# A change to a kernel

A Trainium2 kernel in Tile for eight cores. Each change is traced through the code before it is run; then its result is given, and at the end why.

## The reference

~~~python
import numpy as np
import jax
import jax.numpy as jnp
def _softmax(x, axis=-1):
    return jax.nn.softmax(x, axis=axis)
def _gelu(x):
    return jax.nn.gelu(x, approximate=True)
def _silu(x):
    return jax.nn.silu(x)
def _sigmoid(x):
    return jax.nn.sigmoid(x)
def _layernorm(x, axis=-1, eps=1e-05):
    m = jnp.mean(x, axis=axis, keepdims=True)
    v = jnp.var(x, axis=axis, keepdims=True)
    return (x - m) / jnp.sqrt(v + eps)
def _scatter_add(tgt, idx, src, axis=0):
    return tgt.at[idx].add(src)
def _segment_sum(src, seg, n):
    return jax.ops.segment_sum(src, seg, n)
kernel_name = 'mk_adj_resnorm_d2_adj_r2_9cea06'
def setup_float32(seed: int=0):
    np.random.seed(seed)
    _w = jnp.asarray
    def _rec_inputs():
        import jax
        import jax.numpy as jnp
        _gk = jax.random.key(0)
        x = -9.806e-05 + 1 * jax.random.normal(jax.random.fold_in(_gk, 1), (4096, 128), jnp.float32)
        _w = (1.0 + jnp.arange(4096, dtype=jnp.float32)) ** (-0.5)
        _w = _w / _w.mean()
        _pij = jnp.clip(0.000976562 * _w[:, None] * _w[None, :], 0.0, 1.0)
        _a = jax.random.uniform(jax.random.fold_in(_gk, 2), (4096, 4096)) < _pij
        _a = jnp.logical_or(_a, jnp.eye(4096, dtype=bool))
        _af = _a.astype(jnp.float32)
        _af = _af * jax.random.uniform(jax.random.fold_in(_gk, 3), (4096, 4096), jnp.float32, 0.05, 1)
        adj = _af
        return (x, adj)
    x, adj = _rec_inputs()
    def _L0_gnn_setup():
        import jax, jax.numpy as jnp
        import numpy as np
        def _lap_mul(A, x):
            d = 1.0 / jnp.sqrt(jnp.sum(A, axis=-1))
            return d[:, None] * (A @ (d[:, None] * x))
        key = jax.random.key(0)
        k1, k2, k3, k4, k5, k6 = jax.random.split(key, 6)
        N, D_IN, D_OUT = (2048, 128, 128)
        x = jax.random.normal(k1, (N, D_IN), dtype=jnp.float32)
        A = jax.random.uniform(k2, (N, N), dtype=jnp.float32)
        s1 = 1.0 / np.sqrt(D_IN)
        W1 = jax.random.uniform(k3, (D_IN, D_OUT), minval=-s1, maxval=s1, dtype=jnp.float32)
        b1 = jax.random.uniform(k4, (D_OUT,), minval=-s1, maxval=s1, dtype=jnp.float32)
        W2 = jax.random.uniform(k5, (D_IN, D_OUT), minval=-s1, maxval=s1, dtype=jnp.float32)
        b2 = jax.random.uniform(k6, (D_OUT,), minval=-s1, maxval=s1, dtype=jnp.float32)
        return {'x': x, 'A': A, 'W1': W1, 'b1': b1, 'W2': W2, 'b2': b2, 'sigma': 1, 'k': 4}
    _L0_gnn_all = _L0_gnn_setup()
    _L0_gnn_in = {k: v for k, v in _L0_gnn_all.items() if k in ('W1', 'b1', 'W2', 'b2')}
    del _L0_gnn_all
    def _L1_gnn_setup():
        import jax, jax.numpy as jnp
        import numpy as np
        N = 4096
        D = 128
        key = jax.random.key(0)
        kx, ka, kw1, kw2 = jax.random.split(key, 4)
        x = jax.random.normal(kx, (N, D), dtype=jnp.float32)
        A = jax.random.uniform(ka, (N, N), dtype=jnp.float32)
        s = 0.05
        W1 = jax.random.normal(kw1, (D, D), dtype=jnp.float32) * s
        b1 = jnp.zeros((D,), dtype=jnp.float32)
        W2 = jax.random.normal(kw2, (D, D), dtype=jnp.float32) * s
        b2 = jnp.zeros((D,), dtype=jnp.float32)
        return {'x': x, 'A': A, 'W1': W1, 'b1': b1, 'W2': W2, 'b2': b2}
    _L1_gnn_all = _L1_gnn_setup()
    _L1_gnn_in = {k: v for k, v in _L1_gnn_all.items() if k in ('W1', 'b1', 'W2', 'b2')}
    del _L1_gnn_all
    return {'x': x, 'adj': adj, 'L0_gnn_W1': _L0_gnn_in['W1'], 'L0_gnn_b1': _L0_gnn_in['b1'], 'L0_gnn_W2': _L0_gnn_in['W2'], 'L0_gnn_b2': _L0_gnn_in['b2'], 'L1_gnn_W1': _L1_gnn_in['W1'], 'L1_gnn_b1': _L1_gnn_in['b1'], 'L1_gnn_W2': _L1_gnn_in['W2'], 'L1_gnn_b2': _L1_gnn_in['b2']}
def reference_float32(x, adj, L0_gnn_W1, L0_gnn_b1, L0_gnn_W2, L0_gnn_b2, L1_gnn_W1, L1_gnn_b1, L1_gnn_W2, L1_gnn_b2):
    import jax
    import jax.numpy as jnp
    def _L0_gnn_ref(x, A, W1, b1, W2, b2, sigma, k):
        import jax, jax.numpy as jnp
        import numpy as np
        def _lap_mul(A, x):
            d = 1.0 / jnp.sqrt(jnp.sum(A, axis=-1))
            return d[:, None] * (A @ (d[:, None] * x))
        z = _lap_mul(A, x) @ W1 + b1
        z = jax.nn.leaky_relu(z, negative_slope=0.1)
        sq = jnp.sum(z * z, axis=-1)
        d2 = sq[:, None] + sq[None, :] - 2.0 * (z @ z.T)
        d2 = jnp.maximum(d2, 0.0)
        S = jnp.sqrt(d2 + 1e-10)
        S = jnp.exp(-S / (2.0 * sigma))
        order = jnp.argsort(-S, axis=-1)
        ranks = jnp.argsort(order, axis=-1)
        S = jnp.where(ranks < k, S, 0.0)
        A2 = S + A
        out = _lap_mul(A2, x) @ W2 + b2
        return out
    def _L1_gnn_ref(x, A, W1, b1, W2, b2):
        import jax, jax.numpy as jnp
        import numpy as np
        N = 4096
        D = 128
        h = jax.nn.relu(jnp.matmul(A, jnp.matmul(x, W1)) + b1)
        h = jax.nn.relu(jnp.matmul(A, jnp.matmul(h, W2)) + b2)
        return h
    x = _layernorm(x + _L0_gnn_ref(x, adj, L0_gnn_W1, L0_gnn_b1, L0_gnn_W2, L0_gnn_b2, 1, 4), axis=-1)
    x = _layernorm(x + _L1_gnn_ref(x, adj, L1_gnn_W1, L1_gnn_b1, L1_gnn_W2, L1_gnn_b2), axis=-1)
    return x
_drawn_inputs = setup_float32
def setup_float32(seed=0):
    import zlib
    import numpy as np
    out = dict(_drawn_inputs(seed))
    spreads = {'L1_gnn_b1': (0.0, 0.1), 'L1_gnn_b2': (0.0, 0.1)}
    factors = {}
    for name, (base, spread) in spreads.items():
        noise = np.random.default_rng([zlib.crc32(name.encode()), seed]).standard_normal(out[name].shape)
        drawn = base * np.exp(spread * noise) if base else spread * noise
        out[name] = jnp.asarray(drawn.astype(out[name].dtype))
    for name, factor in factors.items():
        out[name] = (out[name] * factor).astype(out[name].dtype)
    return out
def setup_inputs():
    return {k: jnp.asarray(v).astype(jnp.bfloat16) for k, v in setup_float32(0).items()}
def reference(**inputs):
    out = reference_float32(**{k: v.astype(jnp.float32) for k, v in inputs.items()})
    return jax.tree.map(lambda v: v.astype(jnp.bfloat16), out)
~~~

## The kernel

This version passes the check below.

~~~python
from concourse import mybir, bass
F32 = mybir.dt.float32
BF = mybir.dt.bfloat16
F16 = mybir.dt.float16
I32 = mybir.dt.int32
U32 = mybir.dt.uint32
ACTF = mybir.ActivationFunctionType
ALU = mybir.AluOpType
AX = mybir.AxisListType
BETA = 2.0 ** -10
def input_shard_spec():
    s = (("core_a", "core_b", "hbm"), None)
    return {"x": s, "adj": s}
def kernel(tc, ins, outs):
    nc = tc.nc
    out = outs[0]
    te, ve, se, ge = nc.tensor, nc.vector, nc.scalar, nc.gpsimd
    with tc.sbuf_pool(name="sb", bufs=1) as sb, tc.psum_pool(name="ps", bufs=1) as pp, tc.tile_pool(
        name="dr", bufs=1, space=bass.MemoryType.DRAM
    ) as dr:
        A = sb.tile([128, 3, 4096], BF, name="A")
        AT = sb.tile([128, 8, 4, 512], BF, name="AT")
        xs = sb.tile([128, 4, 128], BF, name="xs")
        wts = {k: sb.tile([128, 128], BF, name=k) for k in ("L0_gnn_W1", "L0_gnn_W2", "L1_gnn_W1", "L1_gnn_W2")}
        Y1 = sb.tile([128, 4, 8, 128], F16, name="Y1")
        Z = sb.tile([128, 4, 8, 128], F16, name="Z")
        R = sb.tile([128, 8, 4, 128], BF, name="R")
        Y2 = sb.tile([128, 4, 8, 129], BF, name="Y2")
        X1 = sb.tile([128, 4, 8, 128], BF, name="X1")
        H2 = sb.tile([128, 4, 8, 128], BF, name="H2")
        FIN = sb.tile([128, 8, 4, 128], BF, name="FIN")
        T = dr.tile([4096, 128], BF, name="T")
        K = [sb.tile([128, 4, 1024], F32, name="K%d" % i) for i in range(2)]
        with tc.collective(
            replica_groups=[list(range(8))],
            shared_outs=[Y1[:], Z[:], R[:], Y2[:], X1[:], H2[:], FIN[:], T[:]],
            sems=29,
        ) as cc, tc.manual_schedule():
            sems = list(cc.sems)
            def bcast(dst, src, pat, acq=None):
                s = sems.pop(0)
                inc = cc.remote_dma_broadcast_einops(dst, src, remote_sem=s, repeat=pat)
                cc.wait_inc(s, inc, acquire=[dst if acq is None else acq])
            def big(dt=F32, n=1024):
                return pp.tile([128, n], dt, name="big", tag="big", bufs=2)
            def misc(dt=F32, n=512):
                return pp.tile([128, n], dt, name="misc", tag="misc", bufs=2)
            def acc():
                return pp.tile([128, 512], F32, name="acc", tag="acc", bufs=2)
            xv = ins["x"][:, :].rearrange("(p t) f -> p t f", p=128)
            av = ins["adj"][:, :].rearrange("(p t) j -> p t j", p=128)
            se.preload_act_table_set("natural_log_exp_and_others")
            se.dma_start(out=xs[:], in_=xv)
            brow = {k: sb.tile([1, 128], BF, name=k + "r") for k in ("L0_gnn_b1", "L0_gnn_b2", "L1_gnn_b2")}
            b1c0 = sb.tile([128, 1], BF, name="b1c0")
            for k in ("L0_gnn_W1", "L0_gnn_W2"):
                se.dma_start(out=wts[k][:], in_=ins[k][:, :])
            for k in brow:
                se.dma_start(out=brow[k][:], in_=ins[k][:].unsqueeze(0))
            pieces = [(t, h * 2048, 2048) for t in range(3) for h in range(2)] + [(3, q * 1024, 1024) for q in range(4)]
            def At(t):
                return A[:, 1 if t == 3 else t, :]
            for t, c0, n in pieces[:6]:
                nc.sync.dma_start(out=At(t)[:, c0:c0 + n], in_=av[:, t, c0:c0 + n])
            def load_last():
                for t, c0, n in pieces[6:]:
                    nc.sync.dma_start(out=At(t)[:, c0:c0 + n], in_=av[:, t, c0:c0 + n])
                nc.sync.dma_start(out=b1c0[:], in_=ins["L1_gnn_b1"][:].unsqueeze(1))
                for k in ("L1_gnn_W1", "L1_gnn_W2"):
                    nc.sync.dma_start(out=wts[k][:], in_=ins[k][:, :])
            zero = sb.tile([128, 512], BF, name="zero")
            ve.memset(zero[:], 0.0)
            onesb = sb.tile([128, 128], BF, name="onesb")
            ve.memset(onesb[:], 1.0)
            def warm(n):
                junkp = misc()
                for _ in range(n):
                    te.matmul(junkp[:], lhsT=zero[:, 0:128], rhs=zero[:], start=True, stop=True)
            warm(9)
            dif = sb.tile([128, 128], I32, name="dif")
            ge.iota(dif[:], pattern=[[1, 128]], base=0, channel_multiplier=-1)
            idb = sb.tile([128, 128], BF, name="idb")
            ve.tensor_scalar(idb[:], dif[:], 0.0, None, ALU.is_equal)
            idh = sb.tile([128, 128], F16, name="idh")
            ve.tensor_copy(out=idh[:], in_=idb[:])
            negb = sb.tile([128, 128], BF, name="negb")
            ve.memset(negb[:], -1.0)
            ve.memset(R[:], 0.0)
            eps5 = sb.tile([128, 1], F32, name="eps5")
            ve.memset(eps5[:], 1e-5)
            ion = sb.tile([128, 128], I32, name="ion")
            ge.iota(ion[:], pattern=[[1, 128]], base=0, channel_multiplier=0)
            ionb = sb.tile([128, 128], BF, name="ionb")
            ioh = sb.tile([128, 32], I32, name="ioh")
            ge.iota(ioh[:], pattern=[[1, 4], [512, 8]], base=0, channel_multiplier=0)
            iohf = sb.tile([128, 32], F32, name="iohf")
            for i in range(2):
                ge.iota(K[i][:].rearrange("p a b -> p (a b)").bitcast(U32), pattern=[[1, 4], [512, 8], [4, 128]], base=0,
                        channel_multiplier=0)
            xT = sb.tile([128, 512], BF, name="xT")
            xw1 = sb.tile([128, 4, 128], F32, name="xw1")
            xw2 = sb.tile([128, 4, 129], BF, name="xw2")
            xb = sb.tile([128, 4, 128], F32, name="xb")
            b1bc = sb.tile([128, 128], F32, name="b1bc")
            b1c = sb.tile([128, 1], F32, name="b1c")
            b2k = sb.tile([128, 128], BF, name="b2k")
            def xside1():
                m = misc(BF, 1024)
                for t in range(4):
                    te.transpose(m[:, t * 128:(t + 1) * 128], xs[:, t, :], idb[:])
                ve.tensor_copy(out=xT[:], in_=m[:, 0:512])
            def xside2():
                m = misc()
                for t in range(4):
                    te.matmul(m[:, t * 128:(t + 1) * 128], lhsT=xT[:, t * 128:(t + 1) * 128], rhs=wts["L0_gnn_W1"][:],
                              start=(t == 0), stop=(t == 3), skip_group_check=True)
                ve.tensor_copy(out=xw1[:].rearrange("p t f -> p (t f)"), in_=m[:])
                m = misc()
                for t in range(4):
                    te.matmul(m[:, t * 128:(t + 1) * 128], lhsT=xT[:, t * 128:(t + 1) * 128], rhs=wts["L0_gnn_W2"][:],
                              start=(t == 0), stop=(t == 3), skip_group_check=True)
                ve.tensor_copy(out=xw2[:, :, 0:128], in_=m[:].rearrange("p (t f) -> p t f", t=4))
                ve.memset(xw2[:, :, 128], 1.0)
            def xside3():
                m = misc()
                for i, k in enumerate(("L0_gnn_b1", "L0_gnn_b2", "L1_gnn_b2")):
                    te.matmul(m[:, i * 128:(i + 1) * 128], lhsT=onesb[0:1, :], rhs=brow[k][:], start=(i == 0),
                              stop=(i == 2), skip_group_check=True)
                ve.tensor_copy(out=b1bc[:], in_=m[:, 0:128])
                for t in range(4):
                    ve.tensor_tensor(xb[:, t, :], m[:, 128:256], xs[:, t, :], ALU.add)
                ve.tensor_scalar(b2k[:], m[:, 256:384], 1.0 / 128, None, ALU.mult)
                ve.tensor_copy(out=ionb[:], in_=ion[:])
                ve.tensor_copy(out=iohf[:], in_=ioh[:])
            deg = sb.tile([128, 4], F32, name="deg")
            degp = sb.tile([128, 3, 2], F32, name="degp")
            ld = sb.tile([128, 4], F32, name="ld")
            d = sb.tile([128, 4], F32, name="d")
            y1 = sb.tile([128, 4, 128], F16, name="y1")
            def piece(t, c0, n):
                if t < 3:
                    junk = sb.tile([128, 2048], BF, name="junk", tag="junk", bufs=1)
                    se.activation(out=junk[:], in_=At(t)[:, c0:c0 + n], func=ACTF.Copy,
                                  accum_out=degp[:, t, c0 // 2048:c0 // 2048 + 1])
                ptt = big(BF, 2048)
                for g in range(n // 1024):
                    pt = ptt[:, g * 1024:(g + 1) * 1024]
                    r0 = c0 // 512 + 2 * g
                    for q in range(8):
                        r, tj = r0 + q // 4, q % 4
                        te.transpose(pt[:, q * 128:(q + 1) * 128], At(t)[:, r * 512 + tj:r * 512 + 512:4], idb[:])
                    def evac(eng, a, m):
                        o = AT[:, r0 + a:r0 + a + m, :, t * 128:(t + 1) * 128]
                        i = pt[:, a * 512:(a + m) * 512].rearrange("p (a b c) -> p a b c", a=m, b=4)
                        if eng is se:
                            se.activation(out=o, in_=i, func=ACTF.Copy)
                        else:
                            ve.tensor_copy(out=o, in_=i)
                    if r0 == 6 and t == 3:
                        evac(ve, 0, 1)
                        evac(se, 1, 1)
                    else:
                        evac(ve, 0, 2)
            def degree(t):
                if t < 3:
                    se.activation(out=ld[:, t:t + 1], in_=degp[:, t, 0:1], func=ACTF.Ln, bias=degp[:, t, 1:2])
                else:
                    pd = misc()
                    for r in range(8):
                        for tj in range(4):
                            te.matmul(pd[:, 0:1], lhsT=AT[:, r, tj, t * 128:(t + 1) * 128], rhs=onesb[:, 0:1],
                                      start=(r == 0 and tj == 0), stop=(r == 7 and tj == 3))
                    se.activation(out=ld[:, t:t + 1], in_=pd[:, 0:1], func=ACTF.Ln)
                se.activation(out=d[:, t:t + 1], in_=ld[:, t:t + 1], func=ACTF.Exp, scale=-0.5)
                se.activation(out=y1[:, t, :], in_=xw1[:, t, :], func=ACTF.Copy, scale=d[:, t:t + 1])
                bcast(Y1[:, t, :, :], y1[:, t, :], "R p f -> S p R f")
                if t < 3:
                    ge.tensor_tensor(deg[:, t:t + 1], degp[:, t, 0:1], degp[:, t, 1:2], ALU.add)
                else:
                    ve.tensor_copy(out=deg[:, t:t + 1], in_=pd[:, 0:1])
            a1 = [acc(), acc()]
            def reg(a, t):
                return a[t % 2][:, (t // 2) * 128:(t // 2 + 1) * 128]
            def lap(a, Y, t, tj, start=False, stop=False):
                for r in range(8):
                    te.matmul(a(t), lhsT=AT[:, r, tj, t * 128:(t + 1) * 128],
                              rhs=Y[:, tj, r, 0:128], start=start and r == 0, stop=stop and r == 7,
                              skip_group_check=True)
            def lap1(t, tj):
                lap(lambda t: reg(a1, t), Y1, t, tj, start=(tj == 0 and t < 2), stop=(tj == 3))
            piece(*pieces[0])
            xside1()
            piece(*pieces[1])
            xside2()
            degree(0)
            piece(*pieces[2])
            xside3()
            piece(*pieces[3])
            load_last()
            degree(1)
            piece(*pieces[4])
            piece(*pieces[5])
            degree(2)
            lap1(0, 0)
            lap1(1, 0)
            for i in range(6, 10):
                piece(*pieces[i])
            lap1(2, 0)
            degree(3)
            bcast(T[:, :].rearrange("(r p t) f -> r p t f", r=8, t=4), xw2[:, :, 0:128], "R p t f -> S R p t f", T[:, :])
            ve.tensor_copy(out=b1c[:], in_=b1c0[:])
            lap1(3, 0)
            for tj in range(1, 3):
                for t in range(4):
                    lap1(t, tj)
            zv = sb.tile([128, 4, 128], F32, name="zv")
            zn = sb.tile([128, 4, 128], F16, name="zn")
            zT = sb.tile([128, 4, 128], F16, name="zT")
            z2 = sb.tile([128, 4, 128], F16, name="z2")
            sq = sb.tile([128, 4], F32, name="sq")
            hm = sb.tile([128, 4, 3], BF, name="hm")
            r1 = sb.tile([128, 4], F32, name="r1")
            rT = sb.tile([3, 4, 128], BF, name="rT")
            cs = sb.tile([128, 4], F32, name="cs")
            al = sb.tile([128, 4], F32, name="al")
            nb = sb.tile([128, 4], F32, name="nb")
            ncs = sb.tile([128, 4], F32, name="ncs")
            def z_v(t):
                c = slice(t, t + 1)
                ve.scalar_tensor_tensor(zv[:, t, :], reg(a1, t), d[:, c], b1bc[:], ALU.mult, ALU.add)
            def z_n(t):
                ve.scalar_tensor_tensor(zn[:, t, :], zv[:, t, :], 0.1, zv[:, t, :], ALU.mult, ALU.max)
                junk = sb.tile([128, 128], F32, name="zsq", tag="zsq", bufs=2)
                se.activation(out=junk[:], in_=zn[:, t, :], func=ACTF.Square, accum_out=sq[:, t:t + 1])
            def z_t(t):
                zp[t] = misc(F16, 1024)
                te.transpose(zp[t][:, 0:128], zn[:, t, :], idh[:])
            def z_s(t):
                ve.tensor_copy(out=zT[:, t, :], in_=zp[t][:, 0:128])
                se.activation(out=z2[:, t, :], in_=zp[t][:, 0:128], func=ACTF.Copy, scale=2.0)
                bcast(Z[:, t, :, :], zT[:, t, :], "R p c -> S p R c")
            def sq_split(a, b):
                c = slice(a, b)
                ve.tensor_copy(out=hm[:, c, 0], in_=sq[:, c])
                ve.tensor_tensor(r1[:, c], sq[:, c], hm[:, c, 0], ALU.subtract)
                ve.tensor_copy(out=hm[:, c, 1], in_=r1[:, c])
                ve.tensor_tensor(hm[:, c, 2], r1[:, c], hm[:, c, 1], ALU.subtract)
            def sq_send(a, b):
                pr = misc(BF, 1024)
                for t in range(a, b):
                    te.transpose(pr[0:3, t * 128:(t + 1) * 128], hm[:, t, :], idb[:])
                ve.tensor_copy(out=rT[:, a:b, :].rearrange("p a b -> p (a b)"), in_=pr[0:3, a * 128:b * 128])
                bcast(R[0:3, :, a:b, :], rT[:, a:b, :], "R p t c -> S p R t c")
            def key_scale(a, b):
                c = slice(a, b)
                ve.tensor_scalar(cs[:, c], sq[:, c], mu[:], 1e-18, ALU.add, ALU.add)
                ve.reciprocal(al[:, c], cs[:, c])
                ge.tensor_scalar(ncs[:, c], cs[:, c], -1.0, None, ALU.mult)
                ve.scalar_tensor_tensor(nb[:, c], al[:, c], -1.0, sq[:, c], ALU.mult, ALU.mult)
                ve.tensor_scalar(nb[:, c], nb[:, c], -BETA, None, ALU.add)
            zp = {}
            mu = sb.tile([128, 1], F32, name="mu")
            mj = sb.tile([128, 4], F32, name="mj")
            lap1(0, 3)
            z_v(0)
            lap1(1, 3)
            z_n(0)
            z_v(1)
            z_n(1)
            lap1(2, 3)
            z_t(0)
            z_s(0)
            z_v(2)
            z_n(2)
            lap1(3, 3)
            z_t(1)
            z_s(1)
            z_v(3)
            z_t(2)
            z_n(3)
            z_s(2)
            z_t(3)
            sq_split(0, 3)
            z_s(3)
            sq_send(0, 3)
            pm = misc()
            te.matmul(pm[:, 0:3], lhsT=onesb[:], rhs=hm[:, 0:3, 0], start=True, stop=True)
            se.activation(out=mj[:, 0:3], in_=pm[:, 0:3], func=ACTF.Copy, accum_out=mu[:], scale=1.0 / (384 * 16))
            key_scale(0, 3)
            sq_split(3, 4)
            key_scale(3, 4)
            xg = A[:, 0, 0:2048].rearrange("p (a b c) -> p a b c", a=4, b=4)
            oh = A[:, 0, 2048:4096].rearrange("p (a b c) -> p a b c", a=4, b=4)
            eh = sb.tile([128, 16, 32], BF, name="eh")
            d2 = sb.tile([128, 4], F32, name="d2")
            S = sb.tile([128, 4, 4], F32, name="S")
            y2 = sb.tile([128, 4, 129], BF, name="y2")
            vv, v8 = {}, {}
            lab = sb.tile([128, 16], U32, name="lab")
            lp = sb.tile([128, 16], U32, name="lp")
            lh = sb.tile([128, 16], U32, name="lh")
            lpf = sb.tile([128, 16], F32, name="lpf")
            lhf = sb.tile([128, 16], F32, name="lhf")
            s1 = sb.tile([128, 4, 4], F32, name="s1")
            ls = sb.tile([128, 4, 4], F32, name="ls")
            sr = sb.tile([128, 4, 4], F32, name="sr")
            ss = sb.tile([128, 4], F32, name="ss")
            l2 = sb.tile([128, 4], F32, name="l2")
            noh = A[:, 2, 0:2048].rearrange("p (a b) -> p a b", a=16)
            def gram(t, tj):
                k16 = K[t % 2][:].rearrange("p a b -> p (a b)").bitcast(F16)
                g = big()
                for e in range(2):
                    te.matmul(g[:, e * 512:(e + 1) * 512], lhsT=z2[:, t, :],
                              rhs=Z[:, tj, 4 * e:4 * e + 4, :].rearrange("p a b -> p (a b)"), start=True, stop=False)
                for e in range(2):
                    te.matmul(g[:, e * 512:(e + 1) * 512], lhsT=negb[:], rhs=R[:, 4 * e:4 * e + 4, tj, :], start=False,
                              stop=True)
                se.activation(out=k16[:, tj * 2048 + 1:(tj + 1) * 2048:2], in_=g[:], func=ACTF.Identity,
                              bias=nb[:, t:t + 1], scale=al[:, t:t + 1])
                if tj == 0:
                    vv[t] = sb.tile([128, 4, 8], F32, name="vv", tag="vv", bufs=2)
                ve.max(out=vv[t][:, tj, :], in_=K[t % 2][:, tj, :])
                if tj == 3:
                    v8[t] = sb.tile([128, 8], F32, name="v8", tag="v8", bufs=2)
                    ve.max(out=v8[t][:], in_=vv[t][:].rearrange("p a b -> p (a b)"))
            def post_v8(t):
                c = slice(t, t + 1)
                ve.tensor_scalar(s1[:, t, :], v8[t][:].bitcast(F16)[:, 1:8:2], BETA, ncs[:, c], ALU.add, ALU.mult)
                ve.tensor_scalar(lab[:, 4 * t:4 * t + 4], v8[t][:].bitcast(U32)[:, 0:4], 0xFFF, None, ALU.bitwise_and)
                ve.tensor_scalar(s1[:, t, :], s1[:, t, :], 0.0, 1e-10, ALU.max, ALU.add)
            def gather(t, ks=range(4)):
                for k in ks:
                    ge.indirect_dma_start(out=xg[:, t, k, :], out_offset=None, in_=T[:, :],
                                          in_offset=bass.IndirectOffsetOnAxis(ap=lab[:, 4 * t + k:4 * t + k + 1], axis=0))
            def pa(t, i):
                c = slice(t, t + 1)
                if i == 0:
                    se.activation(out=ls[:, t, :], in_=s1[:, t, :], func=ACTF.Ln)
                elif i == 1:
                    se.activation(out=sr[:, t, :], in_=ls[:, t, :], func=ACTF.Exp, scale=0.5)
                elif i == 2:
                    se.activation(out=S[:, t, :], in_=sr[:, t, :], func=ACTF.Exp, scale=-0.5, accum_out=ss[:, c])
                elif i == 3:
                    se.activation(out=l2[:, c], in_=ss[:, c], func=ACTF.Ln, bias=deg[:, c])
                elif i == 4:
                    se.activation(out=d2[:, c], in_=l2[:, c], func=ACTF.Exp, scale=-0.5)
            def send_y2(t, eng):
                if eng is se:
                    se.activation(out=y2[:, t, :], in_=xw2[:, t, :], func=ACTF.Copy, scale=d2[:, t:t + 1])
                else:
                    eng.tensor_scalar(y2[:, t, :], xw2[:, t, :], d2[:, t:t + 1], None, ALU.mult)
                bcast(Y2[:, t, :, :], y2[:, t, :], "R p f -> S p R f")
            a2 = [acc(), acc()]
            todo2 = [(tj, t, r) for tj in range(3) for t in range(4) for r in range(8)]
            def lap2(n):
                for tj, t, r in todo2[:n]:
                    te.matmul(reg(a2, t), lhsT=AT[:, r, tj, t * 128:(t + 1) * 128], rhs=Y2[:, tj, r, 0:128],
                              start=(tj == 0 and r == 0 and t < 2), stop=False, skip_group_check=True)
                del todo2[:n]
            for t in range(4):
                for c in range(4):
                    gram(t, c)
                    if t == 0 and c == 0:
                        sq_send(3, 4)
                    if t and c == 0:
                        post_v8(t - 1)
                    if t > 1 and c == 0:
                        pa(t - 2, 3)
                        pa(t - 2, 4)
                        send_y2(t - 2, ge)
                    if t and c:
                        pa(t - 1, c - 1)
                    if t and c == 1:
                        gather(t - 1, range(3 if t == 3 else 4))
                    if (t, c) >= (2, 3):
                        lap2(5)
            pa(2, 3)
            pa(2, 4)
            send_y2(2, se)
            gather(2, range(3, 4))
            post_v8(3)
            for i in range(5):
                pa(3, i)
            gather(3, range(1))
            send_y2(3, se)
            gather(3, range(1, 4))
            lap2(64 - 25)
            ve.tensor_scalar(lp[:], lab[:], 2, 127, ALU.logical_shift_right, ALU.bitwise_and)
            ve.tensor_scalar(lh[:], lab[:], 0xE03, None, ALU.bitwise_and)
            ve.tensor_copy(out=lpf[:], in_=lp[:])
            ve.tensor_copy(out=lhf[:], in_=lh[:])
            def one_hot(t, eng):
                for q in range(4 * t, 4 * t + 4):
                    ve.tensor_scalar(noh[:, q, :], ionb[:], lpf[:, q:q + 1], None, ALU.is_equal)
                m = misc(BF, 1024)
                for k in range(4):
                    te.transpose(m[:, k * 128:(k + 1) * 128], noh[:, 4 * t + k, :], idb[:])
                o = oh[:, t, :, :].rearrange("p k i -> p (k i)")
                if eng is se:
                    se.activation(out=o, in_=m[:, 0:512], func=ACTF.Copy)
                else:
                    ve.tensor_copy(out=o, in_=m[:, 0:512])
            one_hot(0, se)
            one_hot(1, se)
            lap2(16)
            one_hot(2, se)
            one_hot(3, se)
            lap2(16)
            ve.tensor_tensor(eh[:], iohf[:].unsqueeze(1).broadcast_to([128, 16, 32]),
                             lhf[:].unsqueeze(2).broadcast_to([128, 16, 32]), ALU.is_equal)
            ve.tensor_tensor(eh[:], eh[:], S[:].rearrange("p t k -> p (t k)").unsqueeze(2).broadcast_to([128, 16, 32]),
                             ALU.mult)
            wm = sb.tile([128, 16, 32], BF, name="wm")
            w = sb.tile([128, 16], F32, name="w")
            ml = misc()
            for q in range(16):
                te.matmul(ml[:, q * 32:(q + 1) * 32], lhsT=oh[:, q // 4, q % 4, :], rhs=Y2[:, :, :, 128],
                          start=(q == 0), stop=(q == 15), skip_group_check=True)
            dws = A[:, 1, 0:2048].rearrange("p (a b) -> p a b", a=16)
            def w_m(hh):
                hs = slice(hh * 8, hh * 8 + 8)
                ve.tensor_tensor(wm[:, hs, :], ml[:, hh * 256:(hh + 1) * 256].rearrange("p (a b) -> p a b", a=8),
                                 eh[:, hs, :], ALU.mult)
            def w_r(hh):
                hs = slice(hh * 8, hh * 8 + 8)
                ve.tensor_reduce(w[:, hs], wm[:, hs, :], AX.X, ALU.add)
            def w_d(t):
                for q in range(4 * t, 4 * t + 4):
                    if q in (2, 3, 6, 7, 11, 15):
                        se.activation(out=dws[:, q, :], in_=idb[:], func=ACTF.Copy, scale=w[:, q:q + 1])
                    else:
                        (ge if q in (10, 14) else ve).tensor_scalar(dws[:, q, :], idb[:], w[:, q:q + 1], None, ALU.mult)
            w_m(0)
            w_m(1)
            w_r(0)
            w_r(1)
            for t in range(4):
                w_d(t)
            todo2 += [(3, t, r) for t in range(4) for r in range(8)]
            lap2(32)
            for t in range(4):
                for k in range(4):
                    te.matmul(reg(a2, t), lhsT=dws[:, 4 * t + k, :], rhs=xg[:, t, k, :], start=False,
                              stop=(t > 1 and k == 3), skip_group_check=True)
            rt = sb.tile([128, 4, 128], F32, name="rt")
            x1 = sb.tile([128, 4, 128], BF, name="x1")
            x1f = sb.tile([128, 4, 128], F32, name="x1f")
            st = sb.tile([128, 4, 6], F32, name="st")
            mv = sb.tile([128, 4, 2], F32, name="mv")
            lv = sb.tile([128, 4], F32, name="lv")
            rstd = sb.tile([128, 4], F32, name="rstd")
            def ln_r(t):
                ve.scalar_tensor_tensor(rt[:, t, :], reg(a2, t), d2[:, t:t + 1], xb[:, t, :],
                                        ALU.mult, ALU.add)
            def ln_s(t):
                ve.bn_stats(st[:, t, :], rt[:, t, :])
            def ln_g(t):
                ve.bn_aggr(mv[:, t, :], st[:, t, :])
                se.activation(out=lv[:, t:t + 1], in_=mv[:, t, 1:2], func=ACTF.Ln, bias=eps5[:])
                se.activation(out=rstd[:, t:t + 1], in_=lv[:, t:t + 1], func=ACTF.Exp, scale=-0.5)
            nmr = sb.tile([128, 4], F32, name="nmr")
            def ln_b(t):
                if t < 3:
                    ve.scalar_tensor_tensor(nmr[:, t:t + 1], mv[:, t, 0:1], -1.0, rstd[:, t:t + 1], ALU.mult, ALU.mult)
                    se.activation(out=x1[:, t, :], in_=rt[:, t, :], func=ACTF.Identity, bias=nmr[:, t:t + 1],
                                  scale=rstd[:, t:t + 1])
                else:
                    ve.tensor_scalar(x1[:, t, :], rt[:, t, :], mv[:, t, 0:1], rstd[:, t:t + 1], ALU.subtract, ALU.mult)
                bcast(X1[:, t, :, :], x1[:, t, :], "R p f -> S p R f")
            ln_r(0)
            ln_s(0)
            ln_r(1)
            ln_g(0)
            ln_s(1)
            ln_r(2)
            ln_g(1)
            ln_b(0)
            ln_s(2)
            ln_r(3)
            ln_g(2)
            ln_b(1)
            ln_s(3)
            ln_g(3)
            ln_b(2)
            ln_b(3)
            for t in range(4):
                ve.tensor_scalar(x1f[:, t, :], rt[:, t, :], mv[:, t, 0:1], rstd[:, t:t + 1], ALU.subtract, ALU.mult)
            warm(9)
            def two():
                b = big()
                return [b[:, 0:512], b[:, 512:1024]]
            a3 = two() + two()
            a3b = sb.tile([128, 512], BF, name="a3b")
            hT = sb.tile([128, 512], BF, name="hT")
            h2 = sb.tile([128, 4, 128], BF, name="h2")
            ph1 = misc()
            ph2 = misc()
            def lapT(a, Y, t, tj):
                for r in range(8):
                    te.matmul(a[t][:, 0:128], lhsT=Y[:, tj, r, :],
                              rhs=AT[:, r, tj, t * 128:(t + 1) * 128], start=(tj == 0 and r == 0), stop=(tj == 3 and r == 7),
                              skip_group_check=True)
            def h_a(t):
                c = slice(t * 128, (t + 1) * 128)
                ve.tensor_copy(out=a3b[:, c], in_=a3[t][:, 0:128])
            def h_b(t):
                c = slice(t * 128, (t + 1) * 128)
                te.matmul(ph1[:, c], lhsT=wts["L1_gnn_W1"][:], rhs=a3b[:, c], start=(t == 0), stop=(t == 3),
                          skip_group_check=True)
                se.activation(out=hT[:, c], in_=ph1[:, c], func=ACTF.Relu, bias=b1c[:])
            def h_c(t):
                c = slice(t * 128, (t + 1) * 128)
                te.matmul(ph2[:, c], lhsT=hT[:, c], rhs=wts["L1_gnn_W2"][:], start=(t == 0), stop=(t == 3),
                          skip_group_check=True)
                ve.tensor_copy(out=h2[:, t, :], in_=ph2[:, c])
                bcast(H2[:, t, :, :], h2[:, t, :], "R p f -> S p R f")
            for tj in range(3):
                for t in range(2):
                    lapT(a3, X1, t, tj)
            lapT(a3, X1, 0, 3)
            h_a(0)
            lapT(a3, X1, 1, 3)
            h_a(1)
            h_b(0)
            for tj in range(4):
                lapT(a3, X1, 2, tj)
                if tj == 0:
                    h_c(0)
                    h_b(1)
                if tj == 1:
                    h_c(1)
            h_a(2)
            for tj in range(4):
                lapT(a3, X1, 3, tj)
                if tj == 0:
                    h_b(2)
                if tj == 1:
                    h_c(2)
            h_a(3)
            a4 = [acc(), acc()] + two()
            def lap4(t, tj):
                if tj == 0:
                    te.matmul(a4[t][:, 0:128], lhsT=onesb[:], rhs=b2k[:], start=True, stop=False,
                              skip_group_check=True)
                lap(lambda t: a4[t][:, 0:128], H2, t, tj, stop=(tj == 3))
            ro = sb.tile([128, 4, 128], F32, name="ro")
            fo = sb.tile([128, 4, 128], BF, name="fo")
            st2 = sb.tile([128, 4, 6], F32, name="st2")
            mv2 = sb.tile([128, 4, 2], F32, name="mv2")
            lv2 = sb.tile([128, 4], F32, name="lv2")
            rs2 = sb.tile([128, 4], F32, name="rs2")
            ov = out[:, :].rearrange("(r p t) f -> p r t f", r=8, t=4)
            def fin_r(t):
                ve.scalar_tensor_tensor(ro[:, t, :], a4[t][:, 0:128], 0.0, x1f[:, t, :], ALU.max, ALU.add)
            def fin_s(t):
                ve.bn_stats(st2[:, t, :], ro[:, t, :])
            def fin_g(t):
                ve.bn_aggr(mv2[:, t, :], st2[:, t, :])
                se.activation(out=lv2[:, t:t + 1], in_=mv2[:, t, 1:2], func=ACTF.Ln, bias=eps5[:])
                se.activation(out=rs2[:, t:t + 1], in_=lv2[:, t:t + 1], func=ACTF.Exp, scale=-0.5)
            def fin_f(t):
                ve.tensor_scalar(fo[:, t, :], ro[:, t, :], mv2[:, t, 0:1], rs2[:, t:t + 1], ALU.subtract, ALU.mult)
            def fin_send(t, n):
                bcast(FIN[:, :, t:t + n, :], fo[:, t:t + n, :], "R p t f -> S p R t f")
            def fin_out(t):
                nc.sync.dma_start(out=ov[:, :, t:t + 2, :], in_=FIN[:, :, t:t + 2, :])
            lap4(0, 0)
            h_b(3)
            lap4(1, 0)
            h_c(3)
            for tj in range(1, 3):
                for t in range(2):
                    lap4(t, tj)
            lap4(0, 3)
            fin_r(0)
            fin_s(0)
            fin_g(0)
            lap4(1, 3)
            fin_r(1)
            fin_s(1)
            fin_g(1)
            fin_f(0)
            fin_f(1)
            fin_send(0, 2)
            fin_out(0)
            for t in range(2, 4):
                for tj in range(4):
                    lap4(t, tj)
                fin_r(t)
                fin_s(t)
                fin_g(t)
                fin_f(t)
                fin_send(t, 1)
            fin_out(2)
~~~

## The check

Each version is built for the chip and then run in the instruction-level simulator with its race detector on. The run must end, and the outputs must be finite and agree with the reference within bounds. A version can fail by a data race, a semaphore race, a deadlock, NaN or inf, wrong values, a read of memory that it has not written, or a refusal by the build. The simulator fills memory that was never written with NaN and refuses most reads of bytes that still belong to an earlier tile. Tile gives a tile its slot at its first write; tiles of one tag take their slots in the order in which the code first writes them, while other ready work may be reordered; a deadlock over slots is found when the kernel is built.

## Change 1, to the kernel above

~~~diff
--- before.py
+++ after.py
@@ -58,13 +58,15 @@
             for k in brow:
                 se.dma_start(out=brow[k][:], in_=ins[k][:].unsqueeze(0))
             pieces = [(t, h * 2048, 2048) for t in range(3) for h in range(2)] + [(3, q * 1024, 1024) for q in range(4)]
-            def At(t):
-                return A[:, 1 if t == 3 else t, :]
+            def At(t, c0):
+                if t == 3:
+                    return A[:, 0 if c0 < 2048 else 1, (c0 % 2048):(c0 % 2048) + 1024]
+                return A[:, t, c0:c0 + 2048]
             for t, c0, n in pieces[:6]:
-                nc.sync.dma_start(out=At(t)[:, c0:c0 + n], in_=av[:, t, c0:c0 + n])
+                nc.sync.dma_start(out=At(t, c0), in_=av[:, t, c0:c0 + n])
             def load_last():
                 for t, c0, n in pieces[6:]:
-                    nc.sync.dma_start(out=At(t)[:, c0:c0 + n], in_=av[:, t, c0:c0 + n])
+                    nc.sync.dma_start(out=At(t, c0), in_=av[:, t, c0:c0 + n])
                 nc.sync.dma_start(out=b1c0[:], in_=ins["L1_gnn_b1"][:].unsqueeze(1))
                 for k in ("L1_gnn_W1", "L1_gnn_W2"):
                     nc.sync.dma_start(out=wts[k][:], in_=ins[k][:, :])
@@ -115,6 +117,7 @@
                     te.matmul(m[:, t * 128:(t + 1) * 128], lhsT=xT[:, t * 128:(t + 1) * 128], rhs=wts["L0_gnn_W1"][:],
                               start=(t == 0), stop=(t == 3), skip_group_check=True)
                 ve.tensor_copy(out=xw1[:].rearrange("p t f -> p (t f)"), in_=m[:])
+            def xside2b():
                 m = misc()
                 for t in range(4):
                     te.matmul(m[:, t * 128:(t + 1) * 128], lhsT=xT[:, t * 128:(t + 1) * 128], rhs=wts["L0_gnn_W2"][:],
@@ -138,29 +141,27 @@
             d = sb.tile([128, 4], F32, name="d")
             y1 = sb.tile([128, 4, 128], F16, name="y1")
             def piece(t, c0, n):
-                if t < 3:
-                    junk = sb.tile([128, 2048], BF, name="junk", tag="junk", bufs=1)
-                    se.activation(out=junk[:], in_=At(t)[:, c0:c0 + n], func=ACTF.Copy,
-                                  accum_out=degp[:, t, c0 // 2048:c0 // 2048 + 1])
                 ptt = big(BF, 2048)
-                for g in range(n // 1024):
-                    pt = ptt[:, g * 1024:(g + 1) * 1024]
-                    r0 = c0 // 512 + 2 * g
-                    for q in range(8):
-                        r, tj = r0 + q // 4, q % 4
-                        te.transpose(pt[:, q * 128:(q + 1) * 128], At(t)[:, r * 512 + tj:r * 512 + 512:4], idb[:])
-                    def evac(eng, a, m):
-                        o = AT[:, r0 + a:r0 + a + m, :, t * 128:(t + 1) * 128]
-                        i = pt[:, a * 512:(a + m) * 512].rearrange("p (a b c) -> p a b c", a=m, b=4)
-                        if eng is se:
-                            se.activation(out=o, in_=i, func=ACTF.Copy)
-                        else:
-                            ve.tensor_copy(out=o, in_=i)
-                    if r0 == 6 and t == 3:
-                        evac(ve, 0, 1)
-                        evac(se, 1, 1)
+                for q in range(n // 128):
+                    a, tj = q // 4, q % 4
+                    te.transpose(ptt[:, q * 128:(q + 1) * 128], At(t, c0)[:, a * 512 + tj:a * 512 + 512:4], idb[:])
+                def evac(eng, a, m):
+                    o = AT[:, c0 // 512 + a:c0 // 512 + a + m, :, t * 128:(t + 1) * 128]
+                    i = ptt[:, a * 512:(a + m) * 512].rearrange("p (a b c) -> p a b c", a=m, b=4)
+                    if eng is se:
+                        se.activation(out=o, in_=i, func=ACTF.Copy)
                     else:
-                        evac(ve, 0, 2)
+                        ve.tensor_copy(out=o, in_=i)
+                if t == 3 and c0 == 3072:
+                    evac(ve, 0, 1)
+                    evac(se, 1, 1)
+                else:
+                    for a in range(0, n // 512, 2):
+                        evac(ve, a, 2)
+            def accum(t, c0, n):
+                junk = sb.tile([128, 2048], BF, name="junk", tag="junk", bufs=1)
+                se.activation(out=junk[:], in_=At(t, c0), func=ACTF.Copy,
+                              accum_out=degp[:, t, c0 // 2048:c0 // 2048 + 1])
             def degree(t):
                 if t < 3:
                     se.activation(out=ld[:, t:t + 1], in_=degp[:, t, 0:1], func=ACTF.Ln, bias=degp[:, t, 1:2])
@@ -188,16 +189,23 @@
                               skip_group_check=True)
             def lap1(t, tj):
                 lap(lambda t: reg(a1, t), Y1, t, tj, start=(tj == 0 and t < 2), stop=(tj == 3))
+            accum(*pieces[0])
+            accum(*pieces[1])
             piece(*pieces[0])
             xside1()
+            xside2()
             piece(*pieces[1])
-            xside2()
             degree(0)
+            load_last()
+            accum(*pieces[2])
+            accum(*pieces[3])
             piece(*pieces[2])
+            xside2b()
+            piece(*pieces[3])
+            degree(1)
+            accum(*pieces[4])
+            accum(*pieces[5])
             xside3()
-            piece(*pieces[3])
-            load_last()
-            degree(1)
             piece(*pieces[4])
             piece(*pieces[5])
             degree(2)
~~~

### Trace

1. The hunks in order.
 - `At(t)` becomes `At(t, c0)`. For t<3 it is `A[:, t, c0:c0 + 2048]`. For t=3 it is plane 0 or plane 1 of `A`, columns 0:1024 or 1024:2048.
 - The load loops use the new `At`.
 - `xside2` is split. `xside2b` now holds the W2 product and writes `xw2`, using tag `misc`.
 - `piece` loses its accumulation and its per-1024 loop. It touches `ptt` (tag `big`, 2 banks) and `AT`. The new `accum` holds the ACT sum into `degp` and `junk`.
 - The call order changes. `load_last()` moves to directly after `degree(0)`, `accum` comes before the pieces, and `xside3` moves down.

2. Shapes in `piece`. For pieces[0]=(0,0,2048), q runs 0..15, so a is 0..3 and tj is 0..3. The slice `a * 512 + tj:a * 512 + 512:4` has 128 columns, and at a=3 it ends at 2048, the width of `At(0,0)`. For pieces[6]=(3,0,1024), q runs 0..7 and a ends at 1, so the slice ends at 1024, the width of the t=3 view. `ptt` is [128,2048] BF, 4 KiB, as before. The evacuations at a=0 and a=2 cover 4 blocks, starting at r=c0//512. For pieces[9], c0=3072 gives r=6 and r=7, one per engine. The indices hold.

3. Does every transpose pair stay in one PSUM bank? One block is 128 BF columns, 256 bytes, and q=7 ends exactly at 2 KiB. An evacuation of m=2 covers 1024 BF, which is one bank. Element pairs start on 4-byte boundaries with even runs, the layout in which the Trainium skill's PSUM page says each transposed 2-byte element lands at its own address.

4. Who writes `xw1` and `xw2` before their readers? `degree(0)` reads `xw1`, which `xside2()` wrote two calls earlier. `xw2` is first read by the broadcast into `T` after `degree(3)`, and `xside2b()` runs before `piece(*pieces[3])`. `b1bc`, `xb`, `ionb` and `iohf` are read from `z_v` onwards, and `xside3()` runs before pieces[4]. All four are covered by the printed order.

5. The tags. `junk` has bufs=1 and only ACT writes it, so successive `accum` calls follow one another. `misc` has two slots. `xside1`, `xside2`, `xside2b` and `xside3` each take one and evacuate it inside the same function, so no later call holds up an earlier release. `big` sees one `ptt` per piece, with its evacuation written directly after. No slot cycle appears.

6. Where does `load_last` now write, and what is still to be read there? pieces[6..9] are (3,0), (3,1024), (3,2048), (3,3072).
 - c0=0: `A[:, 0, 0:1024]`.
 - c0=1024: `A[:, 0, 1024:2048]`.
 - c0=2048: `A[:, 1, 0:1024]`.
 - c0=3072: `A[:, 1, 1024:2048]`.
 Plane 0, columns 0:2048, held pieces[0]=(0,0,2048). Its readers `accum(*pieces[0])` and `piece(*pieces[0])` both come before `load_last()`, so that half is a plain write after read.

7. Plane 1, columns 0:2048, held pieces[2]=(1,0,2048). Its readers are `accum(*pieces[2])` and `piece(*pieces[2])`. The new order is `degree(0)`, `load_last()`, `accum(*pieces[2])`, `accum(*pieces[3])`, `piece(*pieces[2])`. So the overwrite is written before both readers. Is that a race? Dependencies are taken from program order: the second DMA into `A[:, 1, 0:2048]` waits for the first, and both readers wait for the second. Everything is ordered, so the readers always see row block t=3, columns 2048:4096, in place of row block t=1, columns 0:2048. In the earlier code plane 1 was refilled only after pieces[2] and pieces[3] had been issued.

8. The first consequence. `degp[:, 1, 0]` is the sum of row i+2 over columns 2048:4096, where i = 512·core + 4p + 1. `degp[:, 1, 1]` from pieces[3] is the true second half of row i. `AT[:, 0:4, :, 128:256]` also holds the wrong rows. That alone makes the t=1 rows wrong by far more than rounding.

9. Can the false degree be zero? The true row always has its diagonal entry through `jnp.eye`, scaled by at least 0.05. For i<2048 (cores 0 to 3) the diagonal of row i lies in columns 0:2048, which are lost. The diagonal of row i+2 lies at column i+2, also at most 2047, so it is not in the replacing half. Only random edges in columns 2048:4096 remain.
 The edge probability is about 0.000976562·w_i·w_j. The mean of (1+j)^-0.5 is near 0.031, so w_j over the upper half averages about 0.59, and one half row expects about 1.18·w_i edges. Both halves together expect about 2.36·w_i. Near i=1024, w_i is about 1 and the chance of no edge is about 9 per cent. Near i=2045, w_i is about 0.7 and the chance is about 19 per cent. Cores 0 to 3 have 512 such rows, so dozens of rows are expected with both halves exactly zero.

10. Follow a zero row through `degree(1)`. `se.activation(out=ld..., in_=degp[:, t, 0:1], func=ACTF.Ln, bias=degp[:, t, 1:2])` takes the logarithm of 0+0, mathematically minus infinity. `func=ACTF.Exp, scale=-0.5` then gets plus infinity, and the Trainium skill's ScalarE page gives +Inf for exp at +Inf only by overflow of the function; its stated constant is +Inf→+Inf. So `d` is inf and `y1[:, 1, :]` is xw1·inf. The broadcast carries it into `Y1` on all cores, and `lap1` multiplies those rows by mostly zero entries of `AT`, where 0·inf is NaN. Correction on the special value of Ln: the Trainium skill does not state Ln's constant at zero. A very negative finite result would still overflow Exp, and only a mild clamp would leave finite wrong values.

11. The remaining places. `accum` for pieces[4] and [5] reads plane 2, which nothing overwrites there. `xg` and `oh` in plane 0 and `dws` in plane 1 are written much later than pieces[6..9] are read. `b1c0` and the L1 weights merely arrive earlier.

12. Weighing. One fault is certain on every schedule: row block 1 reads its left half after row block 3 has replaced it. The accesses are ordered, so a race report is unlikely, and no wait or slot cycle came up. With these inputs the fault empties whole rows on cores 0 to 3, so the logarithm of zero in `degree(1)` should put inf and then NaN on the way before any comparison of values. Wrong finite values are the second candidate.

Verdict before the run: it produces NaN or inf (chance of passing: 2 in 100).

### Result

The version produced NaN or inf.

~~~text
concourse.bass_interp.WorkerFailure: Worker process crashed during simulation: 1 (exit code 1), 2 (exit code 1), 3 (exit code 1), 4 (exit code 1)
Worker 1 raised bass_rust.NonfiniteError: dt.float32@degp_182_set+2:[[6, 128], [1, 1]]_acted has 1 nonfinite elements, 0.78125%
(The other workers' errors are in this exception's `raised`, and on stderr.)
~~~

## Trying a fix

Step 7 found this fault. The message names `degp` at offset 2 in rows of 6, which is `degp[:, 1, 0]` in `degree(1)`: one of 128 results is nonfinite, step 10's Ln of zero. `load_last()` must follow `piece(*pieces[2])`.

~~~diff
--- before.py
+++ after.py
@@ -197,8 +197,8 @@
             piece(*pieces[1])
             degree(0)
-            load_last()
             accum(*pieces[2])
             accum(*pieces[3])
             piece(*pieces[2])
+            load_last()
             xside2b()
             piece(*pieces[3])
~~~

Both readers of plane 1, columns 0:2048, now precede its refill, so the loads wait for them and row block 1 keeps its own left half. Plane 0 was already free, and `pieces[3]` lies in columns 2048:4096, untouched. No tile, slot or semaphore is added, and `b1c0` and the L1 weights still arrive before their readers. A second fault hidden by the early stop is the remaining risk, and it looks small. Chance of passing: 94 in 100.

The patched version passed the check.

The run confirms that this order passes the check; the patched version was not run on a chip. The patch cures the fault. "`load_last()` must follow `piece(*pieces[2])`" is too wide: only its loads of pieces[8] and pieces[9] must, and those of pieces[6] and pieces[7] may stay after `degree(0)`. The move gives up part of that early position in the program; splitting `load_last()` is another place to mend.

## Why change 1 failed

A read takes what the last write before it in program order left, and Tile's waits keep that order. A refill of a reused buffer therefore belongs after the last reader of the old contents in the same columns. That rule comes from the order of the calls in the code. The kernel before the change was protected because its `load_last()` followed `piece(*pieces[3])`. A chip would be harmed too (not run): the printed order loads the wrong rows into `AT` and `degp` whatever `Ln` returns at zero.

The trace in hindsight. The forecast was right, by the true cause. Step 7 decided it, by placing `load_last()` before both readers of pieces[2]; steps 8 and 9 turned that into zero degrees. Step 9's figures recount: about 2.37·w_i edges over both halves, hence about 9 and 18 per cent; the trace's 19 comes from rounding w_i to 0.7.

Step 10 is false in "only by overflow of the function": the Trainium skill's ScalarE page states +Inf→+Inf for exp as a special-value constant. Its doubt about Ln at zero is settled for the simulator: the value is nonfinite there. The chip's constant stays open. The later inf in `d` and NaN in `lap1` were not reached, since the run stopped at Ln.

Step 7's ordering from program order rested on the builder; no race was reported before the run stopped, and the patched version passed with the race detector on. No second fault showed.

To carry over. When a change moves a reload of a reused buffer, or moves that buffer's readers, list by column range the last reader of each old piece and check that it is written before the reload; ordered accesses raise no race yet can carry the wrong data.
